# A change to a kernel

A Trainium2 kernel in raw Bass. Each change is traced through the code before it is run; then its result is given, and at the end why.

## The inputs

From the reference program:

~~~python
kernel_name = 'mk_cond_resid_d2_seqx_r8_1a7272'
~~~

The reference program's inputs, by name, type and shape:

~~~text
x: float32 [32, 32, 256]
cond_2048: float32 [32, 256]
L1_cond_ada_w: float32 [256, 1536]
L1_cond_ada_b: float32 [1536]
L1_cond_qkv_w: float32 [256, 6144]
L1_cond_qkv_b: float32 [6144]
L1_cond_out_w: float32 [2048, 256]
L1_cond_out_b: float32 [256]
L1_cond_ffn_w1: float32 [256, 1024]
L1_cond_ffn_b1: float32 [1024]
L1_cond_ffn_w2: float32 [1024, 256]
L1_cond_ffn_b2: float32 [256]
~~~

## The kernel

This version passes the check below. Parts that the changes do not touch are left out, as marked.

~~~python
from contextlib import ExitStack
import concourse.bass as bass
from concourse import mybir
F32 = mybir.dt.float32
F32R = mybir.dt.float32r
ALU = mybir.AluOpType
ACT = mybir.ActivationFunctionType
AX_X = mybir.AxisListType.X
P = 128
HALVES = 2
EPS = 1e-6
def cond_resid_block_kernel(nc, x, cond, ada_w, ada_b, qkv_w, qkv_b, out_w, out_b,
                            ffn_w1, ffn_b1, ffn_w2, ffn_b2, out):
    B, T, C = x.shape
    TOK = B * T
    CT = C // P
    INNER = out_w.shape[0]
    NH = INNER // P
    GH = 4
    NG = NH // GH
    HT = TOK // HALVES
    HB = B // HALVES
    TG = HT // P
    QB = P // T
    MLP = ffn_w1.shape[1]
    MT = MLP // P
    ADA = ada_w.shape[1] // P
    SCALE = float(P) ** -0.5
    PIECE = 512
    UNIT_BANKS = 2 * GH + TG
    assert T == 32 and HT == PIECE and GH * P == PIECE and CT == 2 and MT == 8
    B_QKV, B_ADA = 0, 3 * NH
    B_OUT = B_ADA + ADA
    B_F1 = B_OUT + CT
    B_F2 = B_F1 + MT
    NBIAS = B_F2 + CT
    SHIFT1, SCALE1, GATE1, SHIFT2, SCALE2, GATE2 = range(6)
    ADA1 = 2 * CT
    CHUNKS = [(0, HT // 2), (HT // 2, HT // 2), (HT, HT)]
    NC = len(CHUNKS)
    XCH = HT // 2
    NX = TOK // XCH
    XB_B = XCH // T
    SLOTS = C // QB
    CBLK = SLOTS // NX
    NORMS = CHUNKS + [(0, HT), (HT, HT)]
    with ExitStack() as ctx:
        def sb(name, shape, dt=F32):
            return ctx.enter_context(nc.sbuf_tensor(name, shape, dt))
        def sem(name):
            return ctx.enter_context(nc.semaphore(name))
# ... lines 52 to 60 left out
        with nc.sbuf_tensor("conv_out", [P, SLOTS, B], F32) as conv_out:
            pass
        pt = sb("pt", [P, HALVES, GH, TG, P])
        with nc.sbuf_tensor("adaw", [P, CT, ada_w.shape[1]], F32) as adaw:
# ... lines 65 to 69 left out
        pn = sb("pnorm", [P, PIECE])
        ident = sb("ident", [P, P])
        pick = sb("pick", [P, 2, CT, T])
        zrows = sb("zrows", [T - 1, C])
        ones = sb("ones", [P, P])
        rows = sb("rows", [NBIAS, P])
        crow = sb("crow", [B, C])
        bT = sb("bT", [P, NBIAS])
        condT = sb("condT", [P, CT, B])
        adaT = sb("adaT", [P, ADA, B])
        bg = sb("bg", [P, 3, GH])
        mx = sb("mx", [P, GH * TG])
        sm = sb("sm", [P, GH * TG])
        rc = sb("rc", [P, GH * TG])
        ve = sb("ve", [P, TG])
        rs = sb("rs", [P, TG])
        mhalf = sb("mhalf", [P, TG])
        vt = sb("vt", [P, TG, T])
        with nc.sbuf_tensor("toep", [T, T, C], F32) as toep:
            pass
        hh = sb("hh", [P, MT, HT], F32R)
        hl = sb("hl", [P, MT, HT], F32R)
        q_sb = pool[:, 0:2048].rearrange("p (h t) -> p h t", h=GH)
        k_sb = pool[:, 2048:4096].rearrange("p (h t) -> p h t", h=GH)
        v_sb = pool[:, 4096:8192].rearrange("p (s g n) -> p s g n", s=HALVES, g=TG)
        xs = pool[0:T, :].rearrange("p (b c) -> p b c", c=C)
        hf = q_sb
        sq2 = k_sb
        otok = v_sb
        banks = [ctx.enter_context(nc.psum_tensor(f"bank{i}", [P, 512], F32)) for i in range(8)]
        PB, S_BANK, OB, YB = banks[0:3], banks[3], banks[4:6], banks[6:8]
        XB, CB = PB + YB[0:1], [S_BANK, OB[0], OB[1], YB[1]]
        cond_pad = nc.dram_tensor("cond_padded", [2 * T - 1, C], F32)
        s_x, s_toep = sem("x_loaded"), sem("toeplitz_loaded")
        s_zr, s_pad = sem("zero_rows_set"), sem("cond_padded_written")
        s_row = [sem("cond_loaded"), sem("biases_loaded")]
        s_adaw = [sem("adaw_first_loaded"), sem("adaw_rest_loaded")]
        s_raw = [sem(f"raw_{n}_loaded") for n in ("q", "k", "v", "o")]
        s_const, s_id0, s_zero = sem("constants_set"), sem("ident_zeroed"), sem("pt_zeroed")
        s_condt, s_cond = sem("cond_transposed"), sem("cond_copied")
        s_bt, s_btc = sem("biases_transposed"), sem("biases_copied")
        s_bgfree, s_bg = sem("group_biases_free"), sem("group_biases_copied")
        s_cv = sem("conv_blocks")
        s_co = (sem("conv_copied_by_scalar"), sem("conv_copied_by_vector"))
        s_sel = sem("conv_turned")
        s_xc = (sem("xc_copied_by_scalar"), sem("xc_copied_by_vector"))
        s_adap, s_adat = sem("ada_product"), sem("ada_steps")
        s_in, s_mean, s_xm, s_sq = sem("ln_input"), sem("ln_mean"), sem("ln_centred"), sem("ln_squares")
        s_var, s_ve, s_rs, s_rb = sem("ln_var"), sem("ln_var_eps"), sem("ln_rstd"), sem("ln_rstd_spread")
# ... lines 119 to 133 left out
        def part(t, ct, span):
            return t[:, ct, span[0]:span[0] + span[1]]
        def half(t, ct, n):
            return part(t, ct, (n * HT, HT))
        def by_batch(ap):
            return ap.rearrange("p (b t) -> p b t", t=T)
        def ada(chunk, ct, span):
            b0, nb = span[0] // T, span[1] // T
            return adaT[:, CT * chunk + ct, b0:b0 + nb].unsqueeze(2).to_broadcast([P, nb, T])
        def ln_in(n, ct):
            return part(xc if n < NC else yacc, ct, NORMS[n])
        def ln_c(n, ct):
            return part(yacc if n < NC else x0, ct, NORMS[n])
        def ln_sq(n, ct):
            if n < NC:
                return part(x0, ct, NORMS[n])
            return half(x0, ct, 1) if n == NC else sq2[:, ct, :]
        STAT_BANK = [S_BANK, OB[0], OB[1], YB[0], OB[0]]
        RSTD_BANK = [S_BANK, OB[0], OB[1], S_BANK, OB[0]]
        ADA_PARTS = [(0, ADA1), (ADA1, ADA)]
        ADA_BANKS = [YB[1], YB[0]]
        ADA_STEPS = [1, 3]
        ALL, FRONT, BACK = slice(0, HT), slice(0, HT // 2), slice(HT // 2, HT)
        FFN2_PIECES = [(0, 0, YB[0][:, ALL], ALL), (0, 1, YB[1][:, ALL], ALL), (1, 0, YB[0][:, ALL], ALL),
                       (1, 1, YB[1][:, FRONT], FRONT), (1, 1, PB[0][:, FRONT], BACK)]
        out_v = out.rearrange("(n q) t c -> (q t) n c", q=QB)
        qkv_v = qkv_w.rearrange("(k p) n -> p k n", p=P)
        block = ctx.enter_context(nc.Block())
        @block.sync
        def _(sp):
            def load_adaw(i, c0, c1):
                sp.dma_start(adaw[:, :, c0:c1], ada_w.rearrange("(k p) n -> p k n", p=P)[:, :, c0:c1])\
                    .then_inc(s_adaw[i], 16)
            def load_group(hg):
                for i in range(3):
                    if not isinstance(hg, int):
                        sp.wait_ge(s_wlo, hg * 8 - 8 + 2 * i + 2)
                    sp.dma_start(raw[:, 1024 * i:1024 * (i + 1)].rearrange("p (k n) -> p k n", k=CT),
                                 qkv_v[:, :, bass.ds(hg * PIECE + i * INNER, PIECE)]).then_inc(s_raw[i], 16)
                if not isinstance(hg, int):
                    sp.wait_ge(s_wlo, hg * 8)
                sp.dma_start(raw[:, 3072:4096].rearrange("p (h n) -> p h n", h=GH),
                             out_w[bass.ds(hg * PIECE, PIECE), :].rearrange("(h p) n -> p h n", p=P))\
                    .then_inc(s_raw[3], 16)
            sp.dma_start(xs, x.rearrange("b t c -> t b c")).then_inc(s_x, 16)
            sp.wait_ge(s_pad, 32)
            sp.dma_start(toep[:, :, :].rearrange("p u c -> p (u c)"),
                         bass.AP(cond_pad, 0, [[C, T], [1, T * C]])).then_inc(s_toep, 16)
            load_adaw(0, 0, ADA1 * P)
            load_group(0)
            load_adaw(1, ADA1 * P, ADA * P)
            with sp.Fori(1, NG) as hg:
                load_group(hg)
            w1_v = ffn_w1.rearrange("(k p) n -> p k n", p=P)
            w2_v = ffn_w2.rearrange("(k p) n -> p k n", p=P)
            for i in range(4):
                sp.wait_ge(s_wlo, 8 * (NG - 1) + 2 * i + 2)
                dst = raw[:, 1024 * i:1024 * (i + 1)]
                if i < 2:
                    sp.dma_start(dst, w1_v[:, i, :]).then_inc(s_raw[i], 16)
                else:
                    sp.dma_start(dst.rearrange("p (k n) -> p k n", k=4), w2_v[:, 4 * (i - 2):4 * (i - 1), :])\
                        .then_inc(s_raw[i], 16)
            for n in range(2 * HALVES):
                sp.wait_ge(s_fe[n % 2], n // 2 + 1)
                sp.dma_start(out_v[:, 2 * n:2 * n + 2, :],
                             otok[:, 0, n, :].rearrange("p (m c) -> p m c", c=C)).then_inc(s_out, 16)
            sp.wait_ge(s_out, 16 * 2 * HALVES)
        @block.gpsimd
        def _(g):
            g.memset(ident[:, :], 0.0).then_inc(s_id0, 1)
            g.wait_ge(s_id0, 1)
            g.affine_select(out=ident[:, :], in_=ident[:, :], compare_op=ALU.not_equal, fill=1.0,
                            base=0, pattern=[[-1, P]], channel_multiplier=1).then_inc(s_const, 1)
            g.memset(ones[:, :], 1.0 / C).then_inc(s_const, 1)
            g.memset(mhalf[:, :], -0.5).then_inc(s_const, 1)
            g.memset(pick[:, :, :, :], 0.0).then_inc(s_id0, 1)
            g.wait_ge(s_id0, 2)
            g.affine_select(out=pick[:, :, :, :], in_=pick[:, :, :, :], compare_op=ALU.not_equal, fill=1.0,
                            base=1 - T, pattern=[[-T, 2], [-2 * T, CT], [1, T]], channel_multiplier=1)\
                .then_inc(s_const, 1)
            g.wait_ge(s_const, 4)
            def low_parts(hg, pieces):
                for p in pieces:
                    cols = slice(PIECE * p, PIECE * (p + 1))
                    g.wait_ge(s_whi, hg * 8 + (p + 1))
                    g.tensor_tensor(wl[:, cols], raw[:, cols], wh[:, cols].bitcast(F32), ALU.subtract)\
                        .then_inc(s_wlo, 1)
            def rstd(n):
                nt = NORMS[n][1] // P
                g.wait_ge(s_ve, n + 1)
                g.tensor_tensor(rs[:, 0:nt], ve[:, 0:nt], mhalf[:, 0:nt], ALU.pow).then_inc(s_rs, 1)
            low_parts(0, range(0, 2))
            rstd(0)
            low_parts(0, range(2, 6))
            rstd(1)
            g.wait_ge(s_sel, NX)
            g.memset(pt[:, :, :, :, :], 0.0).then_inc(s_zero, 1)
            rstd(2)
            low_parts(0, range(6, 8))
            low_parts(1, range(0, 6))
            with g.Fori(1, NG - 1) as hg:
                low_parts(hg, range(6, 8))
                low_parts(hg + 1, range(0, 6))
            low_parts(NG - 1, range(6, 8))
            low_parts(NG, range(0, 4))
            rstd(3)
            low_parts(NG, range(4, 8))
            def hidden_low(n, m):
                g.wait_ge(s_hhi, MT * n + m + 1)
                g.tensor_tensor(hl[:, m, :], hf[:, m % 4, :], hh[:, m, :].bitcast(F32), ALU.subtract)\
                    .then_inc(s_hlo[0], 1)
            for m in (0, 2, 4):
                hidden_low(0, m)
            rstd(4)
            hidden_low(0, 6)
            for m in (0, 2, 4, 6):
                hidden_low(1, m)
        @block.scalar
        def _(a):
            a.dma_start(crow[:, :], cond).then_inc(s_row[0], 16)
            a.dma_start(cond_pad[0:T, :], cond).then_inc(s_pad, 16)
            a.wait_ge(s_zr, 1)
            a.dma_start(cond_pad[T:2 * T - 1, :], zrows[:, :]).then_inc(s_pad, 16)
            for at, src in ((B_QKV, qkv_b), (B_ADA, ada_b), (B_OUT, out_b), (B_F1, ffn_b1), (B_F2, ffn_b2)):
                n = src.shape[0] // P
                a.dma_start(rows[at:at + n, :], src.rearrange("(n p) -> n p", p=P)).then_inc(s_row[1], 16)
            def high_parts(hg, pieces):
                first = isinstance(hg, int) and hg == 0
                for p in pieces:
                    cols = slice(PIECE * p, PIECE * (p + 1))
                    if p % 2 == 0:
                        a.wait_ge(s_raw[p // 2], hg * 16 + 16)
                        if not first:
                            if p < 6:
                                a.wait_ge(s_proj, hg * 24 - 8 + 4 * (p // 2))
                            else:
                                a.wait_ge(s_y, hg * 4)
                    a.activation(wh[:, cols], raw[:, cols], ACT.Copy).then_inc(s_whi, 1)
            a.wait_ge(s_const, 3)
            a.activation(rs[:, :], mhalf[:, :], ACT.Copy)
            def conv_copy(k):
                a.wait_ge(s_cv, k + 1)
                a.activation(conv_out[:, CBLK * k:CBLK * (k + 1), :],
                             CB[k][:, :].rearrange("p (s b) -> p s b", b=B), ACT.Copy).then_inc(s_co[0], 1)
            def xc_copy(n):
                a.wait_ge(s_sel, n + 1)
                a.activation(xc[:, :, XCH * n:XCH * (n + 1)],
                             XB[n][:, :].rearrange("p (k t) -> p k t", k=CT), ACT.Copy).then_inc(s_xc[0], 1)
            def group_biases(hg, first, count):
                if not (isinstance(hg, int) and hg == 0):
                    if first == 0:
                        a.wait_ge(s_ev, hg * 24)
                    else:
                        a.wait_ge(s_ohi, hg * 8)
                    a.sem_inc(s_bgfree, 1)
                if isinstance(hg, int) and hg == 0:
                    a.wait_ge(s_btc, 1)
                src = bT[:, B_QKV:B_QKV + 3 * NH].rearrange("p (w g h) -> p w g h", w=3, g=NG)
                a.activation(bg[:, first:first + count, :], src[:, first:first + count, bass.ds(hg, 1), :]
                             .rearrange("p w g h -> p w (g h)"), ACT.Copy).then_inc(s_bg, 1)
            def squares(n):
                for ct in range(CT):
                    a.wait_ge(s_xm, CT * n + ct + 1)
                    a.activation(ln_sq(n, ct), ln_c(n, ct), ACT.Square).then_inc(s_sq, 1)
            def x1_high(n):
                for ct in range(CT):
                    a.wait_ge(s_x1f, CT * n + ct + 1)
                    a.activation(part(x1h, ct, NORMS[n]), ln_c(n, ct), ACT.Copy).then_inc(s_hi, 1)
            a.wait_ge(s_bt, 1)
            a.activation(bT[:, :], CB[2][:, 0:NBIAS], ACT.Copy).then_inc(s_btc, 1)
            conv_copy(0)
            conv_copy(2)
            xc_copy(0)
            xc_copy(2)
            squares(0)
            high_parts(0, range(0, 4))
            group_biases(0, 0, 3)
            squares(1)
            x1_high(0)
            high_parts(0, range(4, 6))
            def evac(hg, u, j):
                a.wait_ge(s_proj, hg * 24 + (12 * u + j + 1))
                src = PB[j % 3][:, :]
                if j < 2 * GH:
                    dst = (q_sb if j < GH else k_sb)[:, j % GH, :]
                    a.activation(dst, src, ACT.Identity, bias=bg[:, j // GH, j % GH:j % GH + 1])\
                        .then_inc(s_ev, 1)
                else:
                    a.activation(v_sb[:, u, j - 2 * GH, :], src, ACT.Copy).then_inc(s_ev, 1)
            def evac_chunk(j):
                chunk, i = divmod(j, 6)
                t0, nt = CHUNKS[chunk]
                a.wait_ge(s_proj, j + 1)
                if i < 4:
                    for h in range(2):
                        head = 2 * (i % 2) + h
                        m = a.activation((q_sb if i < 2 else k_sb)[:, head, t0:t0 + nt],
                                         PB[j % 3][:, nt * h:nt * (h + 1)], ACT.Identity,
                                         bias=bg[:, i // 2, head:head + 1])
                    m.then_inc(s_ev, 1)
                else:
                    a.activation(v_sb[:, 0, t0 // P + i - 4, :], PB[j % 3][:, :], ACT.Copy).then_inc(s_ev, 1)
            def exps(hg, u):
                a.wait_ge(s_sd, hg * 2 + (u + 1))
                a.activation(pe_[:, :], sd[:, :], ACT.Exp, scale=SCALE).then_inc(s_e, 1)
            def o_high(hg, prev, heads):
                for h in heads:
                    a.wait_ge(s_pv, hg * 8 + (4 * prev + h + 1))
                    a.activation(oh[:, h, :], OB[h % 2][:, :], ACT.Identity,
                                 bias=bg[:, 2, h:h + 1]).then_inc(s_ohi, 1)
            def second_half(hg, last=False):
                for j in (5, 6, 7, 8):
                    evac(hg, 1, j)
# ... lines 348 to 356 left out
                high_parts(hg + 1, range(4, 6))
            def group(hg, last=False):
                group_biases(hg, 0, 2)
                a.wait_ge(s_bg, hg * 2)
# ... lines 361 to 366 left out
                for j in (5, 6, 7, 8, 9):
                    evac(hg, 0, j)
                    if j == 7:
                        high_parts(hg, range(6, 8))
                exps(hg, 0)
                evac(hg, 0, 10)
# ... lines 373 to 378 left out
                o_high(hg, 0, (2, 3))
                second_half(hg, last)
            a.wait_ge(s_bg, 1)
            for j in range(UNIT_BANKS):
                if j == UNIT_BANKS - 1:
                    exps(0, 0)
                evac_chunk(j)
                if j == 1:
                    x1_high(1)
                if j == 3:
                    squares(2)
                if j == 7:
                    x1_high(2)
                if j == 8:
                    high_parts(0, range(6, 8))
            for j in range(4):
                evac(0, 1, j)
            o_high(0, 0, (0, 1))
            evac(0, 1, 4)
            o_high(0, 0, (2, 3))
            second_half(0)
            with a.Fori(1, NG - 1) as hg:
                group(hg)
            group(NG - 1, last=True)
            o_high(NG, -1, range(GH))
            x1_high(3)
            high_parts(NG, range(6, 8))
            def hidden(n, m):
                a.wait_ge(s_f1, MT * n + m + 1)
                if MT * n + m >= 4:
                    a.wait_ge(s_hlo[m % 2], (MT * n + m - 4) // 2 + 1)
                a.activation(hf[:, m % 4, :], PB[m % 3][:, :], ACT.Gelu,
                             bias=bT[:, B_F1 + m:B_F1 + m + 1]).then_inc(s_hf, 1)
                a.wait_ge(s_hf, MT * n + m + 1)
                a.activation(hh[:, m, :], hf[:, m % 4, :], ACT.Copy).then_inc(s_hhi, 1)
            for m in range(MT):
                hidden(0, m)
                if m == 3:
                    squares(4)
            x1_high(4)
            for m in range(MT):
                hidden(1, m)
            for n in range(HALVES):
                a.wait_ge(s_ft, 2 * n + 2)
                a.activation(otok[:, 0, 2 * n + 1, :], OB[1][:, :], ACT.Copy).then_inc(s_fe[1], 1)
        @block.vector
        def _(v):
            v.memset(zrows[:, :], 0.0).then_inc(s_zr, 1)
            v.wait_ge(s_condt, 1)
            v.tensor_copy(condT[:, :, :], CB[3][:, 0:CT * B].rearrange("p (k b) -> p k b", k=CT))\
                .then_inc(s_cond, 1)
            def conv_copy(k):
                v.wait_ge(s_cv, k + 1)
                v.tensor_copy(conv_out[:, CBLK * k:CBLK * (k + 1), :],
                              CB[k][:, :].rearrange("p (s b) -> p s b", b=B)).then_inc(s_co[1], 1)
            def xc_copy(n):
                v.wait_ge(s_sel, n + 1)
                v.tensor_copy(xc[:, :, XCH * n:XCH * (n + 1)],
                              XB[n][:, :].rearrange("p (k t) -> p k t", k=CT)).then_inc(s_xc[1], 1)
            def xc_ready(n):
                if n != 1:
                    v.wait_ge(s_xc[0], 1 if n == 0 else 2)
                if n != 0:
                    v.wait_ge(s_xc[1], n)
            def centre(n):
                v.wait_ge(s_mean, n + 1)
                if n < NC:
                    xc_ready(n)
                else:
                    v.wait_ge(s_in, CT * (n - NC + 1))
                for ct in range(CT):
                    v.tensor_tensor(ln_c(n, ct), ln_in(n, ct), STAT_BANK[n][:, 0:NORMS[n][1]], ALU.subtract)\
                        .then_inc(s_xm, 1)
            def scale_up(n):
                for ct in range(CT):
                    v.wait_ge(s_sq, CT * n + ct + 1)
                    c = by_batch(ln_c(n, ct))
                    v.tensor_tensor(c, c, ada(SCALE1 if n < NC else SCALE2, ct, NORMS[n]), ALU.mult)\
                        .then_inc(s_sc, 1)
            def var_eps(n):
                v.wait_ge(s_var, n + 1)
                if n < 2:
                    nt = NORMS[n][1] // P
                    v.tensor_scalar(ve[:, 0:nt], STAT_BANK[n][:, 0:nt], EPS, None, ALU.add).then_inc(s_ve, 1)
                else:
                    v.transpose(vt[:, :, :], STAT_BANK[n][:, 0:P].rearrange("p (k r) -> p k r", r=T))\
                        .then_inc(s_vt, 1)
                    v.wait_ge(s_vt, n - 1)
                    v.tensor_scalar(ve[:, :], vt[:, :, 0:1].rearrange("p k r -> p (k r)"), EPS, None, ALU.add)\
                        .then_inc(s_ve, 1)
            def norm(n):
                v.wait_ge(s_rb, n + 1)
                v.wait_ge(s_sc, CT * (n + 1))
                for ct in range(CT):
                    v.tensor_tensor(ln_c(n, ct), ln_c(n, ct), RSTD_BANK[n][:, 0:NORMS[n][1]], ALU.mult)\
                        .then_inc(s_mod, 1)
            def shift(n):
                for ct in range(CT):
                    v.wait_ge(s_mod, CT * n + ct + 1)
                    c = by_batch(ln_c(n, ct))
                    v.tensor_tensor(c, c, ada(SHIFT1 if n < NC else SHIFT2, ct, NORMS[n]), ALU.add)\
                        .then_inc(s_x1f, 1)
            def x1_low(n):
                for ct in range(CT):
                    v.wait_ge(s_hi, CT * n + ct + 1)
                    v.tensor_tensor(part(x1l, ct, NORMS[n]), ln_c(n, ct),
                                    part(x1h, ct, NORMS[n]).bitcast(F32), ALU.subtract).then_inc(s_lo, 1)
            def modulation(i):
                (m0, m1), n = ADA_PARTS[i], ADA_PARTS[i][1] - ADA_PARTS[i][0]
                v.wait_ge(s_adap, i + 1)
                v.tensor_tensor(adaT[:, m0:m1, :], ADA_BANKS[i][:, 0:n * B].rearrange("p (m b) -> p m b", b=B),
                                bT[:, B_ADA + m0:B_ADA + m1].unsqueeze(2).to_broadcast([P, n, B]),
                                ALU.add).then_inc(s_adat, 1)
            def one_plus(i, scale):
                v.wait_ge(s_adat, ADA_STEPS[i])
                sc = adaT[:, CT * scale:CT * (scale + 1), :]
                v.tensor_scalar(sc, sc, 1.0, None, ALU.add).then_inc(s_adat, 1)
                v.wait_ge(s_adat, ADA_STEPS[i] + 1)
            def softmax_front(hg, u):
                scores = S_BANK[:, :].rearrange("p (n k) -> p n k", k=T)
                v.wait_ge(s_s, hg * 2 + (u + 1))
                v.tensor_reduce(mx[:, :], scores, AX_X, ALU.max).then_inc(s_mx, 1)
                v.wait_ge(s_mx, hg * 2 + (u + 1))
                v.tensor_tensor(sd[:, :].rearrange("p (n k) -> p n k", k=T), scores,
                                mx[:, :].unsqueeze(2).to_broadcast([P, GH * TG, T]), ALU.subtract)\
                    .then_inc(s_sd, 1)
            def softmax_probs(hg, u):
                e3 = pe_[:, :].rearrange("p (n k) -> p n k", k=T)
                v.wait_ge(s_e, hg * 2 + (u + 1))
                v.tensor_reduce(sm[:, :], e3, AX_X, ALU.add).then_inc(s_sum, 1)
                v.wait_ge(s_sum, hg * 2 + (u + 1))
                v.reciprocal(rc[:, :], sm[:, :]).then_inc(s_rc, 1)
                v.wait_ge(s_rc, hg * 2 + (u + 1))
                v.tensor_tensor(pn[:, :].rearrange("p (n k) -> p n k", k=T), e3,
                                rc[:, :].unsqueeze(2).to_broadcast([P, GH * TG, T]), ALU.mult)\
                    .then_inc(s_pn, 1)
            def softmax_transpose(hg, u, heads=slice(0, GH)):
                v.wait_ge(s_pn, hg * 2 + (u + 1))
                cols = slice(heads.start * TG * T, heads.stop * TG * T)
                for b in range(QB):
                    rows_b = slice(T * b, T * (b + 1))
                    dst = pt[rows_b, u, heads, :, T * b:T * (b + 1)].rearrange("p h g q -> p (h g) q")
                    v.transpose(dst, pn[rows_b, cols].rearrange("p (n k) -> p n k", k=T)).then_inc(s_pt, 1)
            def softmax_back(hg, u):
                softmax_probs(hg, u)
                softmax_transpose(hg, u)
            def o_low(hg, prev, heads):
                group = hg if prev >= 0 else hg - 1
                for h in heads:
                    v.wait_ge(s_ohi, hg * 8 + (4 * prev + h + 1))
                    v.scalar_tensor_tensor(out=ol[:, h, :], in0=OB[h % 2][:, :],
                                           scalar=bT[:, bass.ds(group * GH + (2 * NH + h), 1)],
                                           in1=oh[:, h, :].bitcast(F32), op0=ALU.add, op1=ALU.subtract)\
                        .then_inc(s_olo, 1)
            def add_y(hg, prev, first=False):
                hn = prev % 2
                for ct in range(CT):
                    v.wait_ge(s_y, hg * 4 + (2 * prev + ct + 1))
                    if first:
                        v.tensor_copy(half(yacc, ct, hn), YB[ct][:, :]).then_inc(s_ya, 1)
                    else:
                        v.wait_ge(s_ya, hg * 4 + (2 * prev + ct - 3))
                        v.tensor_tensor(half(yacc, ct, hn), half(yacc, ct, hn), YB[ct][:, :], ALU.add)\
                            .then_inc(s_ya, 1)
            def unit(hg, u, first_y=False):
                o_low(hg, u - 1, range(GH))
                add_y(hg, u - 1, first_y)
                softmax_front(hg, u)
                softmax_back(hg, u)
            conv_copy(1)
            conv_copy(3)
            xc_copy(1)
            xc_copy(3)
            centre(0)
            v.wait_ge(s_btc, 1)
            modulation(0)
            one_plus(0, SCALE1)
            scale_up(0)
            centre(1)
            var_eps(0)
            scale_up(1)
            norm(0)
            shift(0)
            x1_low(0)
            var_eps(1)
            norm(1)
            shift(1)
            x1_low(1)
            centre(2)
            scale_up(2)
            var_eps(2)
            norm(2)
            shift(2)
            x1_low(2)
            modulation(1)
            one_plus(1, SCALE2)
            softmax_front(0, 0)
            softmax_probs(0, 0)
            v.wait_ge(s_zero, 1)
            softmax_transpose(0, 0)
            unit(0, 1, first_y=True)
            unit(1, 0, first_y=True)
            unit(1, 1)
            with v.Fori(2, NG - 1) as hg:
                unit(hg, 0)
                unit(hg, 1)
# ... lines 585 to 596 left out
            def residual_sum(n):
                for ct in range(CT):
                    v.wait_ge(s_in, CT * n + ct + 1)
                    v.tensor_tensor(half(xc, ct, n), half(xc, ct, n), half(yacc, ct, n), ALU.add)\
                        .then_inc(s_xs, 1)
# ... lines 602 to 620 left out
            def hidden_low(n, m):
                v.wait_ge(s_hhi, MT * n + m + 1)
                v.tensor_tensor(hl[:, m, :], hf[:, m % 4, :], hh[:, m, :].bitcast(F32), ALU.subtract)\
                    .then_inc(s_hlo[1], 1)
# ... lines 625 to 648 left out
            def store_copy(n):
                v.wait_ge(s_ft, 2 * n + 1)
                v.tensor_copy(otok[:, 0, 2 * n, :], S_BANK[:, :]).then_inc(s_fe[0], 1)
# ... lines 652 to 658 left out
            gated(4)
            store_copy(1)
        @block.tensor
        def _(pe):
            pe.wait_ge(s_const, 1)
            pe.wait_ge(s_row[0], 16)
            for ct in range(CT):
                m = pe.transpose(CB[3][:, B * ct:B * (ct + 1)], crow[:, ct * P:(ct + 1) * P], ident[0:B, 0:B])
            m.then_inc(s_condt, 1)
            pe.wait_ge(s_x, 16)
            for n in range(NX):
                for i in range(CT * XB_B):
                    ct, b = divmod(i, XB_B)
                    pe.matmul(XB[n][:, T * i:T * (i + 1)], xs[:, XB_B * n + b, P * ct:P * (ct + 1)], ident[0:T, 0:T],
                              start=(i == 0), stop=False, skip_group_check=True)
            pe.wait_ge(s_row[1], 16 * 5)
            pe.transpose(CB[2][:, 0:NBIAS], rows[:, :], ident[0:NBIAS, 0:NBIAS]).then_inc(s_bt, 1)
            def conv(k):
                if k == 2:
                    pe.wait_ge(s_btc, 1)
                if k == 3:
                    pe.wait_ge(s_cond, 1)
                for s in range(CBLK):
                    for j in range(QB):
                        c = SLOTS * j + CBLK * k + s
                        m = pe.matmul(CB[k][T * j:T * (j + 1), B * s:B * (s + 1)], toep[:, :, c], xs[:, :, c],
                                      start=True, stop=True)
                m.then_inc(s_cv, 1)
            def turn(n):
                if n == 0:
                    pe.wait_ge(s_co[0], 2)
                    pe.wait_ge(s_co[1], 2)
                    pe.wait_ge(s_const, 4)
                tiles = XB[n][:, :].rearrange("p (k b t) -> p k b t", k=CT, b=XB_B)
                for b in range(XB_B):
                    for h in range(2):
                        m = pe.matmul(tiles[SLOTS * h:SLOTS * (h + 1), :, b, :], conv_out[:, :, XB_B * n + b],
                                      pick[:, h, :, :], start=False, stop=(b == XB_B - 1), skip_group_check=True)
                m.then_inc(s_sel, 1)
            pe.wait_ge(s_toep, 16)
            for k in range(NX):
                conv(k)
            def mean(n):
                if n >= NC:
                    pe.wait_ge(s_in, CT * (n - NC + 1))
                if n in (0, 2):
                    pe.wait_ge(s_xc[0], n // 2 + 1)
                if n in (1, 2):
                    pe.wait_ge(s_xc[1], n)
                for ct in range(CT):
                    m = pe.matmul(STAT_BANK[n][:, 0:NORMS[n][1]], ones[:, :], ln_in(n, ct),
                                  start=(ct == 0), stop=(ct == CT - 1))
                m.then_inc(s_mean, 1)
            def var(n):
                pe.wait_ge(s_sq, CT * (n + 1))
                if n < 2:
                    for t in range(NORMS[n][1] // P):
                        for ct in range(CT):
                            m = pe.matmul(STAT_BANK[n][:, t:t + 1], ln_sq(n, ct)[:, t * P:(t + 1) * P],
                                          ones[:, 0:1], start=(ct == 0), stop=(ct == CT - 1))
                else:
                    for ct in range(CT):
                        for t in range(TG):
                            m = pe.matmul(STAT_BANK[n][T * t:T * (t + 1), 0:P], ones[:, 0:T],
                                          ln_sq(n, ct)[:, t * P:(t + 1) * P], start=(ct == 0), stop=(ct == CT - 1))
                m.then_inc(s_var, 1)
            def spread(n):
                pe.wait_ge(s_rs, n + 1)
                for k in range(NORMS[n][1] // P):
                    if n < 2:
                        dst = RSTD_BANK[n][:, k * P:(k + 1) * P]
                    else:
                        dst = RSTD_BANK[n][:, :].rearrange("p (t k r) -> p k t r", t=TG, r=T)[:, k]
                    m = pe.matmul(dst, rs[:, k:k + 1].to_broadcast([P, P]), ident[:, :], start=True, stop=True)
                m.then_inc(s_rb, 1)
            def modulation(i):
                m0, m1 = ADA_PARTS[i]
                for c in range(m0, m1):
                    for kt in range(CT):
                        m = pe.matmul(ADA_BANKS[i][:, (c - m0) * B:(c - m0 + 1) * B],
                                      adaw[:, kt, c * P:(c + 1) * P], condT[:, kt, :],
                                      start=(kt == 0), stop=(kt == CT - 1))
                m.then_inc(s_adap, 1)
            turn(0)
            turn(1)
            mean(0)
            turn(2)
            turn(3)
            pe.wait_ge(s_adaw[0], 16)
            modulation(0)
            var(0)
            mean(1)
            spread(0)
            var(1)
            mean(2)
            def three(dst, w_cols, act, start, stop):
                a_hi, a_lo = act
                pe.matmul(dst, wl[:, w_cols], a_hi, start=start, stop=False)
                pe.matmul(dst, wh[:, w_cols], a_lo, start=False, stop=False)
                return pe.matmul(dst, wh[:, w_cols], a_hi, start=False, stop=stop)
            def v_tile(dst, t0):
                tk = slice(t0, t0 + P)
                for kt in range(CT):
                    wc = slice(2048 + PIECE * kt, 2048 + PIECE * (kt + 1))
                    pe.matmul(dst, x1l[:, kt, tk], wh[:, wc], start=(kt == 0), stop=False)
                    pe.matmul(dst, x1h[:, kt, tk], wl[:, wc], start=False, stop=False)
                    m = pe.matmul(dst, x1h[:, kt, tk], wh[:, wc], start=False, stop=(kt == CT - 1))
                return m
            def project(hg, u, js):
                toks = slice(u * HT, (u + 1) * HT)
                for j in js:
# ... lines 770 to 780 left out
                    m.then_inc(s_proj, 1)
            def project_chunk(chunk, banks_of):
                t0, nt = CHUNKS[chunk]
                toks = slice(t0, t0 + nt)
                for i in banks_of:
                    j = 6 * chunk + i
                    if i % 2 == 0:
                        pe.wait_ge(s_wlo, i + 2)
                    if j >= 3:
                        pe.wait_ge(s_ev, j - 2)
                    if i < 4:
                        for h in range(2):
                            for kt in range(CT):
                                c0 = 1024 * (i // 2) + PIECE * kt + P * (2 * (i % 2) + h)
                                m = three(PB[j % 3][:, nt * h:nt * (h + 1)], slice(c0, c0 + P),
                                          (x1h[:, kt, toks], x1l[:, kt, toks]), kt == 0, kt == CT - 1)
                    else:
                        m = v_tile(PB[j % 3][:, :], t0 + P * (i - 4))
                    m.then_inc(s_proj, 1)
            def scores(hg, u):
                pe.wait_ge(s_ev, hg * 24 + (12 * u + (2 * GH if not (isinstance(hg, int) and hg + u == 0) else 10)))
                if not (isinstance(hg, int) and hg + u == 0):
                    pe.wait_ge(s_sd, hg * 2 + u)
                for h in range(GH):
                    for t in range(TG):
                        for b in range(QB):
                            c = t * P + b * T
                            m = pe.matmul(S_BANK[b * T:(b + 1) * T, (h * TG + t) * T:(h * TG + t + 1) * T],
                                          q_sb[:, h, c:c + T], k_sb[:, h, c:c + T], start=True, stop=True)
                m.then_inc(s_s, 1)
            def attend(hg, prev, h, first=False):
                hn = prev % 2
                if h == 0:
                    pe.wait_ge(s_pt, hg * 8 + (4 * prev + 4))
                    pe.wait_ge(s_ev, hg * 24 + (12 * prev + 12))
                if not (first and h < 2):
                    pe.wait_ge(s_olo, hg * 8 + (4 * prev + h - 1))
                for t in range(TG):
                    m = pe.matmul(OB[h % 2][:, t * P:(t + 1) * P], v_sb[:, hn, t, h * P:(h + 1) * P],
                                  pt[:, hn, h, t, :], start=True, stop=True)
                m.then_inc(s_pv, 1)
            def out_proj(hg, prev, h, first=False):
                pe.wait_ge(s_olo, hg * 8 + (4 * prev + h + 1))
                if h == 0:
                    pe.wait_ge(s_wlo, (hg if prev >= 0 else hg - 1) * 8 + 8)
                    if not first:
                        pe.wait_ge(s_ya, hg * 4 + 2 * prev)
                for ct in range(CT):
                    c0 = 3072 + C * h + P * ct
                    m = three(YB[ct][:, :], slice(c0, c0 + P), (oh[:, h, :], ol[:, h, :]), h == 0, h == GH - 1)
                    if h == GH - 1:
                        m.then_inc(s_y, 1)
            def unit(hg, u, first=False, last=False):
                project(hg, u, range(0, 4))
                attend(hg, u - 1, 0, first)
                attend(hg, u - 1, 1, first)
                project(hg, u, (4,))
                attend(hg, u - 1, 2, first)
                out_proj(hg, u - 1, 0, first)
                attend(hg, u - 1, 3, first)
                for h in (1, 2, 3):
                    out_proj(hg, u - 1, h, first)
                project(hg, u, (5, 6, 7, 8))
                scores(hg, u)
                if last:
                    mean(3)
                project(hg, u, (9, 10, 11))
                if last:
                    var(3)
            pe.wait_ge(s_lo, CT)
            pe.wait_ge(s_adat, 2)
            project_chunk(0, (0, 1))
            spread(1)
            project_chunk(0, (2, 3, 4, 5))
            pe.wait_ge(s_lo, CT * 2)
            project_chunk(1, (0,))
            var(2)
            project_chunk(1, (1, 2))
            spread(2)
            project_chunk(1, (3, 4))
            scores(0, 0)
            project_chunk(1, (5,))
            pe.wait_ge(s_adaw[1], 16)
            modulation(1)
            pe.wait_ge(s_lo, CT * 3)
            pe.wait_ge(s_adat, ADA_STEPS[1])
            unit(0, 1, first=True)
            with pe.Fori(1, NG - 1) as hg:
                unit(hg, 0)
                unit(hg, 1)
            unit(NG - 1, 0)
            unit(NG - 1, 1, last=True)
            attend(NG, -1, 0)
            attend(NG, -1, 1)
# ... lines 875 to 880 left out
            for h in (1, 2, 3):
                out_proj(NG, -1, h)
            def ffn1(n, tiles):
                if 0 in tiles:
                    pe.wait_ge(s_lo, CT * (NC + n + 1))
                    pe.wait_ge(s_wlo, 8 * NG + 4)
# ... lines 887 to 895 left out
            def ffn2(piece, k):
                n, ct, bank, toks = FFN2_PIECES[piece]
                pe.wait_ge(s_hlo[k % 2], (MT * n + k) // 2 + 1)
                c0 = 2048 + C * k + P * ct
                m = three(bank, slice(c0, c0 + P), (hh[:, k, toks], hl[:, k, toks]), k == 0, k == MT - 1)
                if k == MT - 1:
                    m.then_inc(s_f2, 1)
# ... lines 903 to 935 left out
_INS = ['x', 'cond_2048', 'L1_cond_ada_w', 'L1_cond_ada_b', 'L1_cond_qkv_w', 'L1_cond_qkv_b', 'L1_cond_out_w',
        'L1_cond_out_b', 'L1_cond_ffn_w1', 'L1_cond_ffn_b1', 'L1_cond_ffn_w2', 'L1_cond_ffn_b2']
_OUTS = [((32, 32, 256), 'float32')]
def kernel(**inputs):
# ... lines 940 to 945 left out
    for name in _INS:
        a = _np.ascontiguousarray(inputs[name])
        arrays[f"in_{name}_dram"] = a
        args.append(nc.dram_tensor(f"in_{name}_dram", a.shape, _mybir.dt.from_np(a.dtype), kind="ExternalInput").ap())
    for i, (shape, dtype) in enumerate(_OUTS):
        dt = _mybir.dt.from_np(_np.dtype(dtype))
        args.append(nc.dram_tensor(f"out_{i}_dram", shape, dt, kind="ExternalOutput").ap())
# ... lines 953 to 957 left out
~~~

## The check

Each version is built for the chip and then run in the instruction-level simulator with its race detector on. The run must end, and the outputs must be finite and agree with the reference within bounds. A version can fail by a data race, a semaphore race, a deadlock, NaN or inf, wrong values, a read of memory that it has not written, or a refusal by the build. The simulator fills memory that was never written with NaN and refuses most reads of bytes that still belong to an earlier tile. The race detector takes semaphore waits and drains, with what follows from them, as order. Queue order serves between TensorE's matmuls and transposes, except in the row-tile case below; on another engine it does not order a compute instruction's write after an earlier compute instruction's read, whatever the distance. It also counts as data races, when nothing orders them, two engines on one PSUM bank and 32-partition quadrant, reads included; two matmuls from different row tiles of one tiling mode into one bank and quadrant; and two Pool instructions in which different Q7 cores both read or both write the same 16 partitions, the cores being counted from each operand's start partition. A wait on an engine's compute instruction covers its earlier compute instructions. Most reads of SBUF or PSUM bytes last written under another tensor's name are refused, padding included.

## Change 1, to the kernel above

~~~diff
--- before.py
+++ after.py
@@ -85,22 +85,29 @@
         rs = sb("rs", [P, TG])
         mhalf = sb("mhalf", [P, TG])
         vt = sb("vt", [P, TG, T])
-        with nc.sbuf_tensor("toep", [T, T, C], F32) as toep:
+        with nc.sbuf_tensor("toep", [P, QB, T, SLOTS], F32) as toep:
             pass
         hh = sb("hh", [P, MT, HT], F32R)
         hl = sb("hl", [P, MT, HT], F32R)
         q_sb = pool[:, 0:2048].rearrange("p (h t) -> p h t", h=GH)
         k_sb = pool[:, 2048:4096].rearrange("p (h t) -> p h t", h=GH)
         v_sb = pool[:, 4096:8192].rearrange("p (s g n) -> p s g n", s=HALVES, g=TG)
-        xs = pool[0:T, :].rearrange("p (b c) -> p b c", c=C)
+        xtok = pool[:, 6144:8192].rearrange("p (n c) -> p n c", c=C)
+        xq = pool[:, 0:2048].rearrange("p (s i n) -> p s i n", s=SLOTS, i=QB)
         hf = q_sb
         sq2 = k_sb
         otok = v_sb
         banks = [ctx.enter_context(nc.psum_tensor(f"bank{i}", [P, 512], F32)) for i in range(8)]
         PB, S_BANK, OB, YB = banks[0:3], banks[3], banks[4:6], banks[6:8]
         XB, CB = PB + YB[0:1], [S_BANK, OB[0], OB[1], YB[1]]
-        cond_pad = nc.dram_tensor("cond_padded", [2 * T - 1, C], F32)
-        s_x, s_toep = sem("x_loaded"), sem("toeplitz_loaded")
+        cond_pad = nc.dram_tensor("cond_padded", [QB, 2 * T - 1, SLOTS], F32)
+        def pad_rows(r0, r1):
+            return bass.AP(cond_pad, r0 * SLOTS, [[SLOTS, r1 - r0], [(2 * T - 1) * SLOTS, QB], [1, SLOTS]])
+        SPREAD_BY_ACT = [(i, g) for g in range(QB) for i in range(QB)][1::3]
+        s_x = [sem(f"x_half{n}_loaded") for n in range(HALVES)]
+        s_toep = sem("toeplitz_loaded")
+        s_tz = (sem("toeplitz_zeroed_by_vector"), sem("toeplitz_zeroed_by_gpsimd"))
+        s_xq = (sem("x_by_channel_by_scalar"), sem("x_by_channel_by_vector"))
         s_zr, s_pad = sem("zero_rows_set"), sem("cond_padded_written")
         s_row = [sem("cond_loaded"), sem("biases_loaded")]
         s_adaw = [sem("adaw_first_loaded"), sem("adaw_rest_loaded")]
@@ -157,6 +164,7 @@
         FFN2_PIECES = [(0, 0, YB[0][:, ALL], ALL), (0, 1, YB[1][:, ALL], ALL), (1, 0, YB[0][:, ALL], ALL),
                        (1, 1, YB[1][:, FRONT], FRONT), (1, 1, PB[0][:, FRONT], BACK)]
         out_v = out.rearrange("(n q) t c -> (q t) n c", q=QB)
+        x_v = x.rearrange("(n q) t c -> (q t) n c", q=QB)
         qkv_v = qkv_w.rearrange("(k p) n -> p k n", p=P)
         block = ctx.enter_context(nc.Block())
         @block.sync
@@ -175,13 +183,17 @@
                 sp.dma_start(raw[:, 3072:4096].rearrange("p (h n) -> p h n", h=GH),
                              out_w[bass.ds(hg * PIECE, PIECE), :].rearrange("(h p) n -> p h n", p=P))\
                     .then_inc(s_raw[3], 16)
-            sp.dma_start(xs, x.rearrange("b t c -> t b c")).then_inc(s_x, 16)
+            for n in range(HALVES):
+                sp.dma_start(xtok[:, 4 * n:4 * n + 4, :], x_v[:, 4 * n:4 * n + 4, :]).then_inc(s_x[n], 16)
             sp.wait_ge(s_pad, 32)
-            sp.dma_start(toep[:, :, :].rearrange("p u c -> p (u c)"),
-                         bass.AP(cond_pad, 0, [[C, T], [1, T * C]])).then_inc(s_toep, 16)
+            for g in (0, 2, 1, 3):
+                sp.wait_ge(s_tz[g // 2], g % 2 + 1)
+                sp.dma_start(toep[T * g:T * (g + 1), g, :, :].rearrange("p u s -> p (u s)"),
+                             bass.AP(cond_pad, g * (2 * T - 1) * SLOTS, [[SLOTS, T], [1, T * SLOTS]]))\
+                    .then_inc(s_toep, 16)
             load_adaw(0, 0, ADA1 * P)
+            load_adaw(1, ADA1 * P, ADA * P)
             load_group(0)
-            load_adaw(1, ADA1 * P, ADA * P)
             with sp.Fori(1, NG) as hg:
                 load_group(hg)
             w1_v = ffn_w1.rearrange("(k p) n -> p k n", p=P)
@@ -212,6 +224,8 @@
             g.affine_select(out=pick[:, :, :, :], in_=pick[:, :, :, :], compare_op=ALU.not_equal, fill=1.0,
                             base=1 - T, pattern=[[-T, 2], [-2 * T, CT], [1, T]], channel_multiplier=1)\
                 .then_inc(s_const, 1)
+            for q in (2, 3):
+                g.memset(toep[:, q, :, :], 0.0).then_inc(s_tz[1], 1)
             g.wait_ge(s_const, 4)
             def low_parts(hg, pieces):
                 for p in pieces:
@@ -223,10 +237,10 @@
                 nt = NORMS[n][1] // P
                 g.wait_ge(s_ve, n + 1)
                 g.tensor_tensor(rs[:, 0:nt], ve[:, 0:nt], mhalf[:, 0:nt], ALU.pow).then_inc(s_rs, 1)
-            low_parts(0, range(0, 2))
             rstd(0)
-            low_parts(0, range(2, 6))
+            low_parts(0, range(0, 4))
             rstd(1)
+            low_parts(0, range(4, 6))
             g.wait_ge(s_sel, NX)
             g.memset(pt[:, :, :, :, :], 0.0).then_inc(s_zero, 1)
             rstd(2)
@@ -252,9 +266,9 @@
         @block.scalar
         def _(a):
             a.dma_start(crow[:, :], cond).then_inc(s_row[0], 16)
-            a.dma_start(cond_pad[0:T, :], cond).then_inc(s_pad, 16)
+            a.dma_start(pad_rows(0, T), cond.rearrange("k (g s) -> k g s", g=QB)).then_inc(s_pad, 16)
             a.wait_ge(s_zr, 1)
-            a.dma_start(cond_pad[T:2 * T - 1, :], zrows[:, :]).then_inc(s_pad, 16)
+            a.dma_start(pad_rows(T, 2 * T - 1), zrows[:, :].rearrange("k (g s) -> k g s", g=QB)).then_inc(s_pad, 16)
             for at, src in ((B_QKV, qkv_b), (B_ADA, ada_b), (B_OUT, out_b), (B_F1, ffn_b1), (B_F2, ffn_b2)):
                 n = src.shape[0] // P
                 a.dma_start(rows[at:at + n, :], src.rearrange("(n p) -> n p", p=P)).then_inc(s_row[1], 16)
@@ -300,16 +314,23 @@
                 for ct in range(CT):
                     a.wait_ge(s_x1f, CT * n + ct + 1)
                     a.activation(part(x1h, ct, NORMS[n]), ln_c(n, ct), ACT.Copy).then_inc(s_hi, 1)
+            for n in range(HALVES):
+                a.wait_ge(s_x[n], 16)
+            for i, g in SPREAD_BY_ACT:
+                a.activation(xq[T * g:T * (g + 1), :, i, :],
+                             xtok[T * i:T * (i + 1), :, SLOTS * g:SLOTS * (g + 1)].rearrange("p n s -> p s n"),
+                             ACT.Copy).then_inc(s_xq[0], 1)
             a.wait_ge(s_bt, 1)
             a.activation(bT[:, :], CB[2][:, 0:NBIAS], ACT.Copy).then_inc(s_btc, 1)
             conv_copy(0)
             conv_copy(2)
             xc_copy(0)
+            squares(0)
             xc_copy(2)
-            squares(0)
-            high_parts(0, range(0, 4))
             group_biases(0, 0, 3)
+            high_parts(0, range(0, 2))
             squares(1)
+            high_parts(0, range(2, 4))
             x1_high(0)
             high_parts(0, range(4, 6))
             def evac(hg, u, j):
@@ -385,12 +406,12 @@
                 evac_chunk(j)
                 if j == 1:
                     x1_high(1)
-                if j == 3:
+                if j == 4:
                     squares(2)
-                if j == 7:
+                if j == 6:
+                    high_parts(0, range(6, 8))
+                if j == 9:
                     x1_high(2)
-                if j == 8:
-                    high_parts(0, range(6, 8))
             for j in range(4):
                 evac(0, 1, j)
             o_high(0, 0, (0, 1))
@@ -424,6 +445,8 @@
         @block.vector
         def _(v):
             v.memset(zrows[:, :], 0.0).then_inc(s_zr, 1)
+            for q in (0, 1):
+                v.memset(toep[:, q, :, :], 0.0).then_inc(s_tz[0], 1)
             v.wait_ge(s_condt, 1)
             v.tensor_copy(condT[:, :, :], CB[3][:, 0:CT * B].rearrange("p (k b) -> p k b", k=CT))\
                 .then_inc(s_cond, 1)
@@ -545,33 +568,41 @@
                 add_y(hg, u - 1, first_y)
                 softmax_front(hg, u)
                 softmax_back(hg, u)
+            for n in range(HALVES):
+                v.wait_ge(s_x[n], 16)
+            for g in range(QB):
+                for i in range(QB):
+                    if (i, g) not in SPREAD_BY_ACT:
+                        v.tensor_copy(xq[T * g:T * (g + 1), :, i, :],
+                                      xtok[T * i:T * (i + 1), :, SLOTS * g:SLOTS * (g + 1)]
+                                      .rearrange("p n s -> p s n")).then_inc(s_xq[1], 1)
             conv_copy(1)
             conv_copy(3)
             xc_copy(1)
-            xc_copy(3)
             centre(0)
             v.wait_ge(s_btc, 1)
             modulation(0)
             one_plus(0, SCALE1)
             scale_up(0)
+            var_eps(0)
             centre(1)
-            var_eps(0)
-            scale_up(1)
             norm(0)
             shift(0)
             x1_low(0)
+            scale_up(1)
             var_eps(1)
+            xc_copy(3)
             norm(1)
             shift(1)
             x1_low(1)
             centre(2)
+            modulation(1)
+            one_plus(1, SCALE2)
             scale_up(2)
             var_eps(2)
             norm(2)
             shift(2)
             x1_low(2)
-            modulation(1)
-            one_plus(1, SCALE2)
             softmax_front(0, 0)
             softmax_probs(0, 0)
             v.wait_ge(s_zero, 1)
@@ -665,12 +696,12 @@
             for ct in range(CT):
                 m = pe.transpose(CB[3][:, B * ct:B * (ct + 1)], crow[:, ct * P:(ct + 1) * P], ident[0:B, 0:B])
             m.then_inc(s_condt, 1)
-            pe.wait_ge(s_x, 16)
             for n in range(NX):
-                for i in range(CT * XB_B):
-                    ct, b = divmod(i, XB_B)
-                    pe.matmul(XB[n][:, T * i:T * (i + 1)], xs[:, XB_B * n + b, P * ct:P * (ct + 1)], ident[0:T, 0:T],
-                              start=(i == 0), stop=False, skip_group_check=True)
+                pe.wait_ge(s_x[n // 2], 16)
+                for i in range(2 * CT):
+                    ct, t = divmod(i, 2)
+                    pe.matmul(XB[n][:, P * i:P * (i + 1)], xtok[:, 2 * n + t, ct * P:(ct + 1) * P], ident[:, :],
+                              start=(i == 0), stop=False, is_transpose=True, skip_group_check=True)
             pe.wait_ge(s_row[1], 16 * 5)
             pe.transpose(CB[2][:, 0:NBIAS], rows[:, :], ident[0:NBIAS, 0:NBIAS]).then_inc(s_bt, 1)
             def conv(k):
@@ -679,10 +710,10 @@
                 if k == 3:
                     pe.wait_ge(s_cond, 1)
                 for s in range(CBLK):
+                    c = CBLK * k + s
                     for j in range(QB):
-                        c = SLOTS * j + CBLK * k + s
-                        m = pe.matmul(CB[k][T * j:T * (j + 1), B * s:B * (s + 1)], toep[:, :, c], xs[:, :, c],
-                                      start=True, stop=True)
+                        m = pe.matmul(CB[k][T * j:T * (j + 1), B * s:B * (s + 1)], toep[:, j, :, c],
+                                      xq[:, c, :, :].rearrange("p i n -> p n i"), start=True, stop=True)
                 m.then_inc(s_cv, 1)
             def turn(n):
                 if n == 0:
@@ -691,11 +722,14 @@
                     pe.wait_ge(s_const, 4)
                 tiles = XB[n][:, :].rearrange("p (k b t) -> p k b t", k=CT, b=XB_B)
                 for b in range(XB_B):
-                    for h in range(2):
-                        m = pe.matmul(tiles[SLOTS * h:SLOTS * (h + 1), :, b, :], conv_out[:, :, XB_B * n + b],
-                                      pick[:, h, :, :], start=False, stop=(b == XB_B - 1), skip_group_check=True)
+                    for q in range(QB):
+                        s0 = T * (q % 2)
+                        m = pe.matmul(tiles[T * q:T * (q + 1), :, b, :], conv_out[:, s0:s0 + T, XB_B * n + b],
+                                      pick[:, q // 2, :, :], start=False, stop=(b == XB_B - 1), skip_group_check=True)
                 m.then_inc(s_sel, 1)
-            pe.wait_ge(s_toep, 16)
+            pe.wait_ge(s_toep, 16 * QB)
+            pe.wait_ge(s_xq[0], len(SPREAD_BY_ACT))
+            pe.wait_ge(s_xq[1], QB * QB - len(SPREAD_BY_ACT))
             for k in range(NX):
                 conv(k)
             def mean(n):
@@ -742,15 +776,16 @@
             turn(0)
             turn(1)
             mean(0)
-            turn(2)
-            turn(3)
             pe.wait_ge(s_adaw[0], 16)
             modulation(0)
             var(0)
+            turn(2)
             mean(1)
             spread(0)
+            turn(3)
             var(1)
-            mean(2)
+            pe.wait_ge(s_adaw[1], 16)
+            modulation(1)
             def three(dst, w_cols, act, start, stop):
                 a_hi, a_lo = act
                 pe.matmul(dst, wl[:, w_cols], a_hi, start=start, stop=False)
@@ -851,7 +886,9 @@
             pe.wait_ge(s_adat, 2)
             project_chunk(0, (0, 1))
             spread(1)
-            project_chunk(0, (2, 3, 4, 5))
+            project_chunk(0, (2, 3))
+            mean(2)
+            project_chunk(0, (4, 5))
             pe.wait_ge(s_lo, CT * 2)
             project_chunk(1, (0,))
             var(2)
@@ -860,8 +897,6 @@
             project_chunk(1, (3, 4))
             scores(0, 0)
             project_chunk(1, (5,))
-            pe.wait_ge(s_adaw[1], 16)
-            modulation(1)
             pe.wait_ge(s_lo, CT * 3)
             pe.wait_ge(s_adat, ADA_STEPS[1])
             unit(0, 1, first=True)
~~~

### Trace

1. Hunks, in order.
- `toep` becomes [P, QB, T, SLOTS]; `xs` is replaced by `xtok` (pool 6144:8192) and `xq` (pool 0:2048).
- `cond_pad` becomes [QB, 63, 64]; `pad_rows`, `SPREAD_BY_ACT`, and semaphores `s_x[2]`, `s_tz`, `s_xq` are new; `x_v` is new.
- SP: two x loads, four `toep` block loads, and `load_adaw(1)` ahead of `load_group(0)`.
- GpSimd: two `toep` memsets; `rstd` and `low_parts` are reordered.
- ACT: reshaped pad DMAs, spread copies into `xq`; `squares`, `high_parts` and `x1_high` move.
- DVE: two `toep` memsets and spread copies; `xc_copy(3)` moves behind `var_eps(1)`; `modulation(1)` moves up.
- PE: x enters XB by transposes; conv contracts 128 rows; `turn` goes by quadrants; `turn(2)`, `turn(3)`, `mean(2)` and `modulation(1)` move.

2. Sizes: B=32, T=32, C=256, TOK=1024, HT=512, QB=4, NX=4, XCH=256, XB_B=8, SLOTS=64, CBLK=16. Old `toep` held 32*256 fp32 per partition, the new one 4*32*64, both 8192 words. `xq` is 64*4*8=2048 words and `xtok` 8*256=2048. No growth.

3. Is `toep` wholly written? `toep[:, q, :, :]` is zeroed for q=0,1 by DVE and q=2,3 by GpSimd, each on all 128 partitions. SP takes g in (0,2,1,3) and waits `s_tz[g // 2]` for `g % 2 + 1`: values 1, 1, 2, 2, each matching the memset of that q. Each block DMA is then ordered after its memset, and PE waits `s_toep` for 64, the full four increments. Closed by `sp.wait_ge(s_tz[g // 2], g % 2 + 1)`.

4. Does the padded DRAM layout agree? `pad_rows(0, 32)` writes address g*63*64 + k*64 + s from cond channel 64g+s; `pad_rows(32, 63)` takes the 31 zero rows. The load reads offset g*63*64 + (p+u)*64 + s with p+u at most 62. Both pad DMAs are covered by `sp.wait_ge(s_pad, 32)`. The contents match the former Toeplitz.

5. Is `xq` right? Copy (i, g) takes token rows 32i..32i+31, channels 64g..64g+63, into partitions 32g.., shape [32, 64, 8] on both sides. There are 16 pairs; `[1::3]` gives indices 1, 4, 7, 10, 13, five for ACT and eleven for DVE. PE waits 5 and 11. In conv, rhs column n*4+i is batch 4n+i, and only the g=j rows of `toep[:, j, :, c]` are nonzero, so block j yields channel 64j+c. Each copy has one SBUF input, so unequal start quadrants on input and output raise no two-input issue. Closed by the two `s_xq` waits.

6. Does XB accumulate properly? For i = 2ct+t the transpose writes columns 128i..., i.e. ct*256 + t*128 + 32q + time; local batch 4t+q, the `(k b t)` layout. Only i=0 has `start`; the others meet clear bits and overwrite. The Trainium skill's PSUM page says an fp32 transpose did set the bit on its outputs, so `turn` with `start=False` adds. In `turn`, pick selects partition 31-t+32h+64k, hence block j=h+2k, channel 128k+64h+s; output quadrant q uses h=q//2 and s0=32*(q%2). Consistent. K is 128 throughout, so no differing row tiles.

7. Is pool reuse ordered? `q_sb` and `v_sb` are rewritten by ACT after `s_proj`; PE reaches projection only past the `s_xq` waits and conv. All readers of `xtok` and `xq` precede that.

8. Does the new sequence deadlock? PE: turn(0), turn(1), mean(0), modulation(0), var(0), turn(2), mean(1), spread(0), turn(3), var(1). var(0) needs squares(0), which follows ACT `xc_copy(0)` and DVE centre(0). ACT `xc_copy(2)` then gets turn(2). spread(0) needs rstd(0), now first on GpSimd, fed by `var_eps(0)`. var(1) needs squares(1), fed by centre(1), which precedes `norm(0)`. The pt memset waits `s_sel` 4, given by turn(3). No cycle appears.

9. Bank reuse at the moved `modulation(1)`. `ADA_BANKS = [YB[1], YB[0]]`, so it writes YB[0], bank 6, columns 0:256 (eight chunks of 32). `XB, CB = PB + YB[0:1], ...` makes XB[3] the same bank. Its contents are read by DVE `xc_copy(3)`, all 512 columns, all quadrants. Is that read finished before PE writes?
- Formerly `mean(2)` stood ahead of `modulation(1)`, and `if n in (1, 2): pe.wait_ge(s_xc[1], n)` demanded `s_xc[1]` >= 2, which is `xc_copy(3)`.
- Now `mean(2)` sits after `project_chunk(0, (2, 3))`, later than `modulation(1)`.
- PE waits by then: `s_xc[1]` >= 1 from mean(1), only `xc_copy(1)`; `s_rs` >= 1; `s_sq` >= 4 in var(1); then `s_adaw[1]` >= 16, a DMA.

10. Could `s_sq` >= 4 imply it? That comes from squares(1), waiting on `s_xm` 4 from centre(1). DVE order is centre(1), norm(0), shift(0), x1_low(0), scale_up(1), `var_eps(1)`, `xc_copy(3)`. The copy is behind centre(1), so nothing follows. Worse, `var_eps(1)` does `v.wait_ge(s_var, n + 1)` with n=1, met only by PE's var(1). The read therefore starts after var(1) completes, exactly when PE goes on to modulation(1) with only the adaw load between. SP issues that load early and unconditionally after the toep loads.

11. Nothing orders the PE write of bank 6 with the DVE read of bank 6. The PSUM page of the Trainium skill makes a TensorE write against a VectorE read on one bank and quadrant a collision even for disjoint columns; here the columns 0:256 coincide as well. `xc` for tokens 768..1023 could also take modulation products.

12. The other moves, briefly. DVE `modulation(1)` follows `xc_copy(3)` on its own queue and waits `s_adap` 2. Moving `load_adaw(1)` earlier writes columns 512:1536, disjoint from part 0. The tensors declared under `adaw` are left out; modulation(1) now reads it earlier than before, which lengthens no lifetime. ACT moves keep counts: `s_sq`, `s_whi` and `s_hi` still rise in index order.

13. Weighing: layouts, counts and the queue order hold. The missing order between `xc_copy(3)` and `modulation(1)` on YB[0] exists on every schedule, because the DVE read is itself held behind var(1). The forecast is a data race on that bank, with wrong values only a later consequence.

Verdict before the run: it fails with a data race (chance of passing: 4 in 100).

### Result

The version failed with a data race.

~~~text
PsumBankConflict: PSUM bank conflict (core 0): DVE READ(bank6) and the earlier PE WRITE(bank6) both use PSUM bank 6, partitions 0-31, and nothing orders them: the earlier instruction is PE instruction #437 and engine DVE is only synchronized with PE instructions through #425.
Prior Instruction I-1737 :  PE Matmult out=[dt.float32@bank6_set+160:[[512, 128], [1, 32]]] in=[dt.float32@condT_set+32:[[64, 128], [1, 32]], dt.float32@adaw_set+2688:[[3072, 128], [1, 128]]] start_tensor_calc=False stop_tensor_calc=True tile_size=(128, 128) tile_position=(0, 0) 
Current Instruction I-876 : DVE TensorCopy wait:S[conv_turned]>=4 out=[dt.float32@xc_set+768:[[2048, 128], [1024, 2], [1, 256]]] in=[dt.float32@bank6_set:[[512, 128], [1, 512]]]  update:S[xc_copied_by_vector]++1
~~~

## Trying a fix

Steps 9 to 11 found this fault: the message's PE Matmult #437, I-1737, is a `modulation(1)` product in bank 6, and I-876 is `xc_copy(3)`, updating `xc_copied_by_vector`. PE needs `s_xc[1]` at 2 before that product. Bank 2's early reuse is already covered by `s_lo`.

~~~diff
--- before.py
+++ after.py
@@ -786,4 +786,5 @@
             var(1)
             pe.wait_ge(s_adaw[1], 16)
+            pe.wait_ge(s_xc[1], 2)
             modulation(1)
             def three(dst, w_cols, act, start, stop):
~~~

`s_xc[1]` reaches 2 only when `xc_copy(3)` has finished reading bank 6. That copy needs `turn(3)`, `var(1)` and `x1_low(0)`; none needs a later PE instruction, so no cycle appears. The wait changes no count or space. The remaining risk is a hidden fault in the moved norms or in left-out code, including the tensors laid over `adaw`, but the printed orders trace clean. Chance of passing: 87 in 100.

The patched version passed the check.

The pass confirms that the wait for `s_xc[1]` at 2 orders `xc_copy(3)` before `modulation(1)` and brings no deadlock; the patched version was not run on a chip. It cures the fault and keeps every move of the change, giving up only that `modulation(1)`, and the TensorE work queued behind it, such as `project_chunk(0, (0, 1))`, may start before the copy has ended. `modulation(1)` could instead go behind the moved `mean(2)`, whose own wait asks the same; no run tested that.

## Why change 1 failed

A TensorE write into a PSUM bank must be ordered, by a wait or by what follows from waits, after another engine's earlier accesses to the same bank and 32-partition quadrant. Before the change, `mean(2)` stood ahead of `modulation(1)`, and its `pe.wait_ge(s_xc[1], n)` with n=2 protected `YB[0]`.

The same fault could occur on a chip (not run). The PSUM page of the Trainium skill says that the hardware does not arbitrate such a pair, that it raises a collision error, and that colliding reads mostly get wrong data.

The trace in hindsight. The forecast before the first run was right. Steps 9 and 10 decided it, and they hold. Step 12's remark on `adaw` lifetimes rests on left-out declarations. The patched version differs from the failing one only in one wait, so its pass also settles, for the simulator and the check's inputs, the doubts in steps 3 to 8 on the Toeplitz blocks, the `xq` copies, the transposed accumulation and the queue order.

To carry over. When a reordering moves a step that carries a semaphore wait, list what that wait also protected for the steps it used to precede. Here that meant checking each PSUM bank's last reader on another engine against the bank's next TensorE writer.
